# A change to a kernel

A Trainium2 kernel in raw Bass. Each change is traced through the code before it is run; then its result is given, and at the end why.

## The inputs

From the reference program:

~~~python
kernel_name = 'mk_cond_resid_d4_seqx_r2_b9a6c9'
~~~

The reference program's inputs, by name, type and shape:

~~~text
x: float32 [128, 128, 2048]
cond_128: float32 [128, 128]
fside_S_0: float32 [128]
L0_cond_weight: float32 [128, 32, 9]
L0_cond_c_weight: float32 [128, 128]
L1_cond_W0: float32 [128, 128]
L1_cond_b0: float32 [128]
L1_cond_W1: float32 [128, 128]
L1_cond_b1: float32 [128]
L1_cond_W2: float32 [128, 8]
L1_cond_b2: float32 [8]
L1_cond_weight: float32 [8, 128, 128, 1]
L1_cond_bias_k: float32 [8, 128]
L2_cond_W0: float32 [128, 128]
L2_cond_b0: float32 [128]
L2_cond_W1: float32 [128, 128]
L2_cond_b1: float32 [128]
L2_cond_W2: float32 [128, 8]
L2_cond_b2: float32 [8]
L2_cond_weight: float32 [8, 128, 128, 1]
L2_cond_bias_k: float32 [8, 128]
L3_cond_weight: float32 [128, 32, 9]
L3_cond_c_weight: float32 [128, 128]
~~~

## The kernel

This version passes the check below. Parts that the changes do not touch are left out, as marked.

~~~python
import concourse.bass as bass
from concourse import mybir
from contextlib import ExitStack
def cond_resid_kernel(nc: bass.Bass, a, out):
    f32, f32r = mybir.dt.float32, mybir.dt.float32r
    ALU, ACT, AX = mybir.AluOpType, mybir.ActivationFunctionType, mybir.AxisListType
    B, C, L = a["x"].shape
    GROUP = a["W0"].shape[0]
    TAPS = a["W0"].shape[1] // C
    G = C // GROUP
    PH = C // GROUP
    N = L // PH
    BLK = (PH + TAPS - 1) // PH
    HALO = BLK // 2
    K = a["e0"].shape[0]
    KI = K + 1
    DMA = 16
    ODD = 2
    ctx = ExitStack()
    with ctx:
        def sb(name, shape, dt=f32):
            return ctx.enter_context(nc.sbuf_tensor(name, shape, dt))
        def sem(name):
            return ctx.enter_context(nc.semaphore(name))
        x_in = sb("x_in", [C, ODD, L])
        x_ch = sb("x_ch", [C, PH, N])
        x_ph = sb("x_ph", [C, G, N])
        x_hi = sb("x_hi", [C, G, N + 2 * HALO], f32r)
        x_lo = sb("x_lo", [C, G, N + 2 * HALO], f32r)
        x1_ph = sb("x1_ph", [C, G, N])
        x1_ch = sb("x1_ch", [C, PH, N])
        x1_hi = sb("x1_hi", [C, PH, N], f32r)
        x1_lo = sb("x1_lo", [C, PH, N], f32r)
        x3_ch = sb("x3_ch", [C, PH, N])
        x3_ph = sb("x3_ph", [C, G, N])
        x3_hi = sb("x3_hi", [C, G, N + 2 * HALO], f32r)
        x3_lo = sb("x3_lo", [C, G, N + 2 * HALO], f32r)
        x4_ph = sb("x4_ph", [C, G, N])
        x4_ch = sb("x4_ch", [C, PH, N])
        x_out = sb("x_out", [C, ODD, L])
        band = [x_out[:, l, 0:BLK * PH * C].rearrange("r (j g o) -> r j g o", j=BLK * PH, g=G)
                for l in range(2)]
        w_hi = [sb(f"w_hi{l}", [C, BLK, G, C], f32r) for l in range(2)]
        w_lo = [sb(f"w_lo{l}", [C, BLK, G, C], f32r) for l in range(2)]
        expert = [sb(f"expert{l}", [C, KI, C]) for l in range(2)]
        mix = [sb(f"mix{l}", [C, B, KI]) for l in range(2)]
        weighted = sb("weighted", [C, KI, C])
        mixed = [sb(f"mixed{l}", [C, C]) for l in range(2)]
        m_t = sb("m_t", [C, C])
        m_hi = sb("m_hi", [C, C], f32r)
        m_lo = sb("m_lo", [C, C], f32r)
        bias1 = sb("bias1", [C, B])
        bias_l = [sb(f"bias_l{l}", [C, B]) for l in range(2)]
        bias4_ch = sb("bias4_ch", [C, B])
        bias4 = sb("bias4", [C, G, B])
        bias3 = sb("bias3", [C, B])
        carried = sb("carried", [C, B])
# ... lines 58 to 60 left out
        ones = sb("ones", [C, C])
        in_rank = sb("in_rank", [C, GROUP])
        spread_cq = sb("spread_cq", [C, GROUP, PH])
        in_group = sb("in_group", [C, G])
        b2 = sb("b2", [1, 2, K])
        bias_k = sb("bias_k", [K, 2, C])
        top = [sb(f"top{l}", [B, 1]) for l in range(2)]
        total = [sb(f"total{l}", [B, 1]) for l in range(2)]
        share = [sb(f"share{l}", [B, 1]) for l in range(2)]
        att = [sb(f"att{l}", [B, KI]) for l in range(2)]
        att_t = [sb(f"att_t{l}", [K, B]) for l in range(2)]
        att_diag = [t[0:B, :, :].rearrange("p g n -> p (g n)")[:, 0:B * KI] for t in (x1_ch, x4_ch)]
        expert_t = x3_ph[:, :, :].rearrange("p g n -> p (g n)")[:, 0:K * C].rearrange(
            "p (k c) -> p k c", k=K)
        vec_part = x3_ch[:, :, :].rearrange("p q n -> p (q n)")[:, 0:B * K].rearrange(
            "p (b k) -> p b k", k=K)
        spare = x3_ph[:, G // 2:, :].rearrange("p g n -> p (g n)")
        small = spare[:, 0:a["small"].shape[1]]
        columns = iter(range(small.shape[1]))
        def take(width):
            first = [next(columns) for _ in range(width)][0]
            return small[:, first:first + width]
        cond_t, side = take(B), take(1)
        w0, w1, cw, w2, b0, b1 = ([take(width) for l in range(2)] for width in (C, C, C, K, 1, 1))
        spare = x3_ch[:, PH // 2:, :].rearrange("p q n -> p (q n)")
        h1, h2 = ([spare[:, (2 * n + l) * B:(2 * n + l + 1) * B] for l in range(2)] for n in range(2))
        bias4_g = x4_ph[:, 0, 0:G * B].rearrange("p (g b) -> p g b", g=G)
        pair = [ctx.enter_context(nc.psum_tensor(f"pair{n}", [C, 2, N], f32)) for n in range(2)]
        quad = ctx.enter_context(nc.psum_tensor("quad", [C, PH, N], f32))
        bank = [pair[0][:, 0, :], pair[0][:, 1, :], *(quad[:, n, :] for n in range(PH)),
                pair[1][:, 0, :], pair[1][:, 1, :]]
        conv_bank = bank[0:2]
        mid_bank = quad
        m_ps = bank[6][:, 0:C]
        vec_ps = pair[1][:, :, 0:K // 2 * B]
        small_loaded = sem("small_operands_loaded")
        rows_loaded = sem("b2_and_bias_k_loaded")
        experts_loaded = sem("experts_loaded")
        expert_t_loaded = sem("transposed_experts_loaded")
        taps_placed = [sem(f"conv_taps_placed{l}") for l in range(2)]
# ... lines 101 to 133 left out
        x_loaded = [sem(f"x_loaded{n}") for n in range(ODD)]
        x_cut = sem("x_half_cut_in_phases")
        x_moved = sem("x_moved_to_phase_rows")
        x_hi_ready = sem("x_high_ready")
        x_lo_ready = sem("x_low_ready")
        conv1_done = sem("conv1_group_done")
        x1_ready = sem("x1_group_evacuated")
        x1_moved = sem("x1_moved_to_channel_rows")
        mix_ready = sem("mixed_matrices_ready")
        m_done = sem("middle_matrix_in_psum")
        m_ready = sem("middle_matrix_in_sbuf")
        m_split = sem("middle_matrix_split")
        bias3_ready = sem("x3_bias_ready")
        x1_high = sem("x1_phase_high_ready")
        x1_split = sem("x1_phase_split")
        mid_done = sem("middle_phase_done")
        x3_ready = sem("x3_half_evacuated")
        x3_moved = [sem(f"x3_group{g}_moved_to_phase_rows") for g in range(G)]
        x3_high = sem("x3_group_high_ready")
        x3_split = sem("x3_group_split")
        bias4_ready = sem("bias4_ready")
        conv4_done = sem("conv4_group_done")
# ... lines 156 to 159 left out
        ALL_ZEROED = 2 + 4 * 2
        THIRDS = 3
        THIRD = B * KI // THIRDS
        def wait(eng, s, value):
            if not (isinstance(value, int) and value <= 0):
                eng.wait_ge(s, value)
        block = ctx.enter_context(nc.Block())
        @block.sync
        def _(sp):
            def load(b, slot):
                sp.dma_start(x_in[:, slot, :], a["x"][b, :, :]).then_inc(x_loaded[slot], DMA)
            def move_x(b):
                for g in range(G):
                    sp.dma_start(x_ph[:, g, :], x_ch[GROUP * g:GROUP * (g + 1), :, :]
                                 ).then_inc(x_moved, DMA)
            def move_x1(b, g):
                sp.wait_ge(x1_ready, G * b + g + 1)
                sp.dma_start(x1_ch[GROUP * g:GROUP * (g + 1), :, :], x1_ph[:, g, :]
                             ).then_inc(x1_moved, DMA)
            def move_x4(b, g):
                if g == 0:
                    wait(sp, x_joined, 2 * b)
                sp.wait_ge(x4_ready, G * b + g + 1)
                sp.dma_start(x4_ch[GROUP * g:GROUP * (g + 1), :, :], x4_ph[:, g, :]
                             ).then_inc(x4_moved, DMA)
            def store(b, slot):
                sp.dma_start(out[b, :, :], x_out[:, slot, :]).then_inc(x_stored[slot], DMA)
            def move_x3(b):
                sp.wait_ge(x3_ready, 2 * b + 2)
                for g in range(G):
                    sp.dma_start(x3_ph[:, g, :], x3_ch[GROUP * g:GROUP * (g + 1), :, :]
                                 ).then_inc(x3_moved[g], DMA)
            def step(b, slot, whole=True):
                if whole or b >= 1:
                    move_x3(b - 1)
                move_x1(b, 0)
                if whole or b + 1 < B:
                    move_x(b + 1)
                for g in range(1, G):
                    move_x1(b, g)
                if whole or b + 3 < B:
                    load(b + 3, (slot + 3) % ODD)
                for g in range(G):
                    if g == G - 1 and (whole or b >= 2):
                        store(b - 2, slot)
                    if whole or b >= 1:
                        move_x4(b - 1, g)
            def place_taps(l):
                sp.wait_ge(band_zeroed, l + 1)
                taps = a[f"W{l}"].rearrange("c (k g o) -> c k g o", k=TAPS, g=G)
                for p in range(PH):
                    rows, first = slice(p, PH * (GROUP - 1) + p + 1, PH), PH - 1 - p
                    sp.dma_start(band[l][rows, first:first + TAPS, :, :], taps
                                 ).then_inc(taps_placed[l], DMA)
            load(0, 0)
            place_taps(0)
            sp.wait_ge(x_cut, 2)
            move_x(0)
            sp.dma_start(expert_t, a["e0_t"].rearrange("k r c -> r k c")).then_inc(expert_t_loaded, DMA)
            load(1, 1)
            place_taps(1)
# ... lines 221 to 231 left out
            for g in range(1, G):
                move_x4(B - 1, g)
            sp.wait_ge(x_joined, 2 * B)
            store(B - 1, 1)
            for slot in range(ODD):
                sp.wait_ge(x_stored[slot], DMA * B // ODD)
        @block.gpsimd
        def _(pool):
            pool.memset(band[0][:, :, :, :], 0.0).then_inc(band_zeroed, 1)
            pool.memset(ident[:, :], 0.0).then_inc(zeroed, 1)
            pool.memset(ones[:, :], 1.0).then_inc(zeroed, 1)
            for h in (x_hi, x_lo, x3_hi, x3_lo):
                for edge in (h[:, :, 0:HALO], h[:, :, N + HALO:N + 2 * HALO]):
                    pool.memset(edge.bitcast(f32), 0.0).then_inc(zeroed, 1)
            pool.wait_ge(zeroed, ALL_ZEROED)
            pool.affine_select(out=ident[:, :], in_=ident[:, :], compare_op=ALU.not_equal, fill=1.0,
                               base=0, pattern=[[-1, C]], channel_multiplier=1
                               ).then_inc(ident_ready, 1)
            pool.memset(band[1][:, :, :, :], 0.0).then_inc(band_zeroed, 1)
        @block.scalar
        def _(act):
            def cut(b, slot, turn, half):
                if half == 0:
                    act.wait_ge(x_loaded[slot], DMA * (turn + 1))
                    wait(act, x_moved, DMA * G * b)
                phases = slice(half * PH // 2, (half + 1) * PH // 2)
                nc.scalar.copy(x_ch[:, phases, :],
                               x_in[:, slot, :].rearrange("c (n p) -> c p n", p=PH)[:, phases, :]
                               ).then_inc(x_cut, 1)
            def round_x(b):
                act.wait_ge(x_moved, DMA * G * (b + 1))
                wait(act, conv1_done, G * b)
                nc.scalar.copy(x_hi[:, :, HALO:N + HALO], x_ph[:, :, :]).then_inc(x_hi_ready, 1)
            act.dma_start(small, a["small"]).then_inc(small_loaded, DMA)
            act.dma_start(b2[:, :, :], a["b2"]).then_inc(rows_loaded, DMA)
            act.dma_start(bias_k[:, :, :], a["bias_k"]).then_inc(rows_loaded, DMA)
            for l in range(2):
                act.dma_start(expert[l][:, 0:K, :], a[f"e{l}"].rearrange("k r c -> r k c")
                              ).then_inc(experts_loaded, DMA)
            for half in range(2):
                cut(0, 0, 0, half)
            act.wait_ge(small_loaded, DMA)
            for l in range(2):
                act.wait_ge(h1_done, l + 1)
                nc.scalar.activation(h1[l][:, :], bank[l][:, 0:B], ACT.Gelu, bias=b0[l][:, :]
                                     ).then_inc(h1_ready, 1)
            for l in range(2):
                act.wait_ge(h2_done, l + 1)
                nc.scalar.activation(h2[l][:, :], bank[2 + l][:, 0:B], ACT.Gelu, bias=b1[l][:, :]
                                     ).then_inc(h2_ready, 1)
            for l in range(2):
                act.wait_ge(top_ready, l + 1)
                nc.scalar.activation(att[l][:, 0:K], bank[4 + l][0:B, 0:K], ACT.Exp, bias=top[l][:, :],
                                     accum_out=total[l][:, :]).then_inc(exp_ready, 1)
            act.wait_ge(bias4_done, 1)
            nc.scalar.copy(bias4[:, :, :].rearrange("p g b -> p (g b)"), bank[7][:, 0:G * B]
                           ).then_inc(bias4_all, 1)
            round_x(0)
            for l in range(2):
                for n in range(THIRDS):
                    act.wait_ge(mix_done, THIRDS * l + n + 1)
                    nc.scalar.copy(
                        mix[l][:, :, :].rearrange("p b k -> p (b k)")[:, n * THIRD:(n + 1) * THIRD],
                        bank[2 + n][:, 0:THIRD]).then_inc(mix_copied, 1)
            for l in range(2):
                act.wait_ge(bias_l_done, l + 1)
                nc.scalar.copy(bias_l[l][:, :], bank[l][:, 0:B]).then_inc(bias_l_ready, 1)
            def join(b, slot, turn, half):
                if half == 0:
                    act.wait_ge(x4_moved, DMA * G * (b + 1))
                    wait(act, x_stored[slot], DMA * turn)
                phases = slice(half * PH // 2, (half + 1) * PH // 2)
                nc.scalar.copy(x_out[:, slot, :].rearrange("c (n p) -> c p n", p=PH)[:, phases, :],
                               x4_ch[:, phases, :]).then_inc(x_joined, 1)
            def evacuate_x1(b, g):
                if g == 0:
                    wait(act, x1_moved, DMA * G * b)
                act.wait_ge(conv1_done, G * b + g + 1)
                nc.scalar.copy(x1_ph[:, g, :], conv_bank[g % 2]).then_inc(x1_ready, 1)
            def evacuate_x4(b, g):
                if g == 0:
                    act.wait_ge(bias4_ready, b + 1)
                    wait(act, x4_moved, DMA * G * b)
                act.wait_ge(conv4_done, G * b + g + 1)
                nc.scalar.activation(x4_ph[:, g, :], conv_bank[g % 2], ACT.Identity,
                                     bias=bias4_now[:, g:g + 1]).then_inc(x4_ready, 1)
            def evacuate_x3(b):
                act.wait_ge(bias3_ready, b + 1)
                for half in range(2):
                    act.wait_ge(mid_done, PH * b + PH // 2 * (half + 1))
                    phases = slice(half * PH // 2, (half + 1) * PH // 2)
                    nc.scalar.activation(x3_ch[:, phases, :], mid_bank[:, phases, :], ACT.Identity,
                                         bias=bias3_now[:, :]).then_inc(x3_ready, 1)
            def step(b, slot, turn, first=False, last=False):
                evacuate_x1(b, 0)
                if not first:
                    join(b - 2, slot, turn - 1, 0)
                evacuate_x1(b, 1)
                if not first:
                    join(b - 2, slot, turn - 1, 1)
                evacuate_x1(b, 2)
                evacuate_x1(b, 3)
                for g in range(G):
                    if not (isinstance(b, int) and b == 0):
                        evacuate_x4(b - 1, g)
                    if g == 0 and not (last and slot == 1):
                        round_x(b + 1)
                    if not last and g in (1, 2):
                        cut(b + 2, slot, turn + 1, g - 1)
                evacuate_x3(b)
            for half in range(2):
                cut(1, 1, 0, half)
            for b in range(2 * ODD):
                step(b, b % ODD, b // ODD, first=(b < 2))
                if b == 1:
                    act.wait_ge(w_lo_ready, 2 * PH)
            with act.Fori(2, B // ODD - 1) as i:
                for odd in range(ODD):
# ... lines 350 to 359 left out
        def _(dve):
# ... lines 361 to 369 left out
            for l in range(2):
                nc.vector.tensor_copy(expert[l][:, K, :], ident[:, :]).then_inc(eye_ready, 1)
                nc.vector.memset(att[l][:, K:KI], 1.0).then_inc(eye_ready, 1)
            dve.wait_ge(small_loaded, DMA)
            for l, to in enumerate((bias1, bias4_ch)):
# ... lines 375 to 381 left out
            def low_x(b):
                dve.wait_ge(x_hi_ready, b + 1)
                nc.vector.tensor_tensor(x_lo[:, :, HALO:N + HALO], x_ph[:, :, :],
                                        x_hi[:, :, HALO:N + HALO].bitcast(f32), ALU.subtract
                                        ).then_inc(x_lo_ready, 1)
            def add_residual(l):
                dve.wait_ge(taps_placed[l], DMA * PH)
                for q in range(PH):
                    column = band[l][:, PH * HALO + PH - 1 - q, :, :]
                    same = ident[:, :].rearrange("r (o q) -> r q o", q=PH)[:, q, :]
                    nc.vector.tensor_tensor(column, column,
                                            same.unsqueeze(1).broadcast_to([C, G, GROUP]), ALU.add
                                            ).then_inc(band_ready, 1)
            def columns_of(l, q):
                return (band[l][:, PH - 1 - q:PH * (BLK - 1) + PH - q:PH, :, :],
                        *(w[l][:, :, :, :].rearrange("r m g (o q) -> r q m g o", q=PH)[:, q]
                          for w in (w_hi, w_lo)))
            def high_weights(l):
                dve.wait_ge(band_ready, PH * (l + 1))
                for q in range(PH):
                    whole, high, _ = columns_of(l, q)
                    nc.vector.tensor_copy(high, whole).then_inc(w_hi_ready, 1)
            def low_weights(l):
                dve.wait_ge(w_hi_ready, PH * (l + 1))
                for q in range(PH):
                    whole, high, low = columns_of(l, q)
                    nc.vector.tensor_tensor(low, whole, high.bitcast(f32), ALU.subtract
                                            ).then_inc(w_lo_ready, 1)
# ... lines 410 to 428 left out
            for l in range(2):
                dve.wait_ge(att_t_done, l + 1)
                nc.vector.tensor_copy(att_t[l][:, :], bank[l][0:K, 0:B]).then_inc(att_t_ready, 1)
            def carry_bias(l):
                of, to = ((bias1, carried), (carried, bias3))[l]
                dve.wait_ge(vec_done, l + 1)
                for h in range(2):
                    ks = slice(h * K // 2, (h + 1) * K // 2)
                    nc.vector.tensor_tensor(vec_part[:, :, ks], mix[l][:, :, ks],
                                            vec_ps[:, h, :].rearrange("p (k b) -> p b k", b=B),
                                            ALU.mult).then_inc(vec_weighted, 1)
                dve.wait_ge(vec_weighted, 2 * l + 2)
                nc.vector.tensor_reduce(to[:, :], vec_part, AX.X, ALU.add).then_inc(vec_summed, 1)
                dve.wait_ge(vec_summed, 3 * l + 1)
                nc.vector.tensor_tensor(to[:, :], to[:, :], of[:, :], ALU.add).then_inc(vec_summed, 1)
                dve.wait_ge(vec_summed, 3 * l + 2)
                nc.vector.tensor_tensor(to[:, :], to[:, :], bias_l[l][:, :], ALU.add
                                        ).then_inc(vec_summed, 1)
            def weight_experts(b, l):
                wait(dve, mix_ready, 2 * b + l)
                nc.vector.tensor_tensor(weighted[:, :, :], expert[l][:, :, :],
                                        mix[l][:, b, :].unsqueeze(2).broadcast_to([C, KI, C]),
                                        ALU.mult).then_inc(weighted_ready, 1)
            def sum_experts(b, l):
                dve.wait_ge(weighted_ready, 2 * b + l + 1)
                nc.vector.tensor_reduce(mixed[l][:, :], weighted[:, :, :].rearrange("p k c -> p c k"),
                                        AX.X, ALU.add).then_inc(mix_ready, 1)
            def copy_m(b):
                dve.wait_ge(m_done, b + 1)
                nc.vector.tensor_copy(m_t[:, :], m_ps).then_inc(m_ready, 1)
            def high_m(b):
                dve.wait_ge(m_ready, b + 1)
                nc.vector.tensor_copy(m_hi[:, :], m_t[:, :]).then_inc(m_split, 1)
            def low_m(b):
                dve.wait_ge(m_split, 2 * b + 1)
                nc.vector.tensor_tensor(m_lo[:, :], m_t[:, :], m_hi[:, :].bitcast(f32), ALU.subtract
                                        ).then_inc(m_split, 1)
            def set_bias3(b):
                if isinstance(b, int) and b == 0:
                    dve.wait_ge(vec_summed, 6)
                wait(dve, x3_ready, 2 * b)
                nc.vector.tensor_scalar(bias3_now[:, :], bias3[:, bass.ds(b, 1)], 0.0, None, ALU.add
                                        ).then_inc(bias3_ready, 1)
            def split_x1(b):
                dve.wait_ge(x1_moved, DMA * G * (b + 1))
                for q in range(PH + 1):
                    if q < PH:
                        nc.vector.tensor_copy(x1_hi[:, q, :], x1_ch[:, q, :]).then_inc(x1_high, 1)
                    if q >= 1:
                        dve.wait_ge(x1_high, PH * b + q)
                        nc.vector.tensor_tensor(x1_lo[:, q - 1, :], x1_ch[:, q - 1, :],
                                                x1_hi[:, q - 1, :].bitcast(f32), ALU.subtract
                                                ).then_inc(x1_split, 1)
            def split_x3(b):
                for g in range(G + 1):
                    if g < G:
                        dve.wait_ge(x3_moved[g], DMA * (b + 1))
                        nc.vector.tensor_copy(x3_hi[:, g, HALO:N + HALO], x3_ph[:, g, :]
                                              ).then_inc(x3_high, 1)
                    if g >= 1:
                        dve.wait_ge(x3_high, G * b + g)
                        nc.vector.tensor_tensor(x3_lo[:, g - 1, HALO:N + HALO], x3_ph[:, g - 1, :],
                                                x3_hi[:, g - 1, HALO:N + HALO].bitcast(f32),
                                                ALU.subtract).then_inc(x3_split, 1)
            def set_bias4(b):
                wait(dve, x4_ready, G * b)
                nc.vector.tensor_scalar(bias4_now[:, :], bias4[:, :, b], 0.0, None, ALU.add
                                        ).then_inc(bias4_ready, 1)
            def step(b, last=False):
                copy_m(b)
                if not last:
                    weight_experts(b + 1, 0)
                high_m(b)
                if not last:
                    sum_experts(b + 1, 0)
                low_m(b)
                split_x3(b - 1)
                if not last:
                    weight_experts(b + 1, 1)
                set_bias3(b)
                if not last:
                    sum_experts(b + 1, 1)
                split_x1(b)
                if not last:
                    low_x(b + 1)
                set_bias4(b)
            low_x(0)
            dve.wait_ge(mix_copied, 2 * THIRDS)
            dve.wait_ge(bias4_all, 1)
            dve.wait_ge(bias_l_ready, 2)
            dve.wait_ge(experts_loaded, 2 * DMA)
            weight_experts(0, 0)
            carry_bias(0)
            sum_experts(0, 0)
            weight_experts(0, 1)
            sum_experts(0, 1)
            carry_bias(1)
            copy_m(0)
            weight_experts(1, 0)
            high_m(0)
            sum_experts(1, 0)
            low_m(0)
            weight_experts(1, 1)
            sum_experts(1, 1)
            set_bias3(0)
            split_x1(0)
            low_x(1)
            add_residual(1)
            high_weights(1)
            low_weights(1)
            set_bias4(0)
            with dve.Fori(1, B - 1) as b:
                step(b)
            step(B - 1, last=True)
            split_x3(B - 1)
        @block.tensor
        def _(pe):
            pe.wait_ge(small_loaded, DMA)
            for l in range(2):
                nc.tensor.matmul(bank[l][:, 0:B], w0[l][:, :], cond_t[:, :], start=True, stop=True
                                 ).then_inc(h1_done, 1)
            for l in range(2):
                nc.tensor.matmul(bank[6 + l][:, 0:B], cw[l][:, :], cond_t[:, :], start=True, stop=True
                                 ).then_inc(ctx_done, 1)
            for l in range(2):
# ... lines 554 to 558 left out
            for l in range(2):
                pe.wait_ge(h2_ready, l + 1)
                nc.tensor.matmul(bank[4 + l][0:B, 0:K], h2[l][:, :], w2[l][:, :], start=True, stop=False)
                nc.tensor.matmul(bank[4 + l][0:B, 0:K], ones[0:1, 0:B], b2[:, l, :], start=False,
                                 stop=True).then_inc(score_done, 1)
            pe.wait_ge(bias4_g_ready, 1)
            pe.wait_ge(masks_ready, 3)
# ... lines 566 to 583 left out
            for l in range(2):
                pe.wait_ge(att_t_ready, l + 1)
                nc.tensor.matmul(bank[l][:, 0:B], bias_k[:, l, :], att_t[l][:, :], start=True,
                                 stop=True).then_inc(bias_l_done, 1)
            def expert_vectors(l):
                w, vector = ((expert_t, bias1), (expert[1], carried))[l]
                for k in range(K):
                    mm = nc.tensor.matmul(vec_ps[:, k // (K // 2), k % (K // 2) * B:][:, 0:B],
                                          w[:, k, :], vector[:, :], start=True, stop=True)
                mm.then_inc(vec_done, 1)
            def conv(l, g, hi, lo, done):
                for m in range(BLK):
                    for w, x in ((w_hi, hi), (w_hi, lo), (w_lo, hi)):
                        mm = nc.tensor.matmul(conv_bank[g % 2], w[l][:, m, g, :], x[:, g, m:m + N],
                                              start=(m == 0 and x is hi and w is w_hi),
                                              stop=(m == BLK - 1 and w is w_lo))
                mm.then_inc(done, 1)
            def conv1(b, groups=range(G)):
                pe.wait_ge(x_lo_ready, b + 1)
                for g in groups:
                    if g >= 2:
                        pe.wait_ge(x1_ready, G * b + g - 1)
                    elif isinstance(b, int) and b == 1:
                        pe.wait_ge(x1_ready, g + 3)
                    elif not isinstance(b, int) or b >= 2:
                        pe.wait_ge(x4_ready, G * (b - 2) + g + 3)
                    conv(0, g, x_hi, x_lo, conv1_done)
            def conv4(b, after_x4=False):
                for g in range(G):
                    pe.wait_ge(x3_split, G * b + g + 1)
                    if g >= 2:
                        pe.wait_ge(x4_ready, G * b + g - 1)
                    elif after_x4:
                        pe.wait_ge(x4_ready, G * (b - 1) + g + 3)
                    else:
                        pe.wait_ge(x1_ready, G * (b + 1) + g + 3)
                    conv(1, g, x3_hi, x3_lo, conv4_done)
            def middle_matrix(b):
                pe.wait_ge(mix_ready, 2 * b + 2)
                wait(pe, m_ready, b)
                nc.tensor.matmul(m_ps, mixed[0][:, :], mixed[1][:, :], start=True, stop=True
                                 ).then_inc(m_done, 1)
            def middle(b):
                wait(pe, x3_ready, 2 * b)
                pe.wait_ge(m_split, 2 * b + 2)
                for q in range(PH):
                    pe.wait_ge(x1_split, PH * b + q + 1)
                    for m, x in ((m_hi, x1_hi), (m_hi, x1_lo), (m_lo, x1_hi)):
                        mm = nc.tensor.matmul(mid_bank[:, q, :], m[:, :], x[:, q, :],
                                              start=(m is m_hi and x is x1_hi), stop=(m is m_lo))
                    mm.then_inc(mid_done, 1)
            def step(b):
                middle_matrix(b)
                conv1(b)
                conv4(b - 1)
                middle(b)
            pe.wait_ge(bias4_all, 1)
            pe.wait_ge(expert_t_loaded, DMA)
            expert_vectors(0)
            pe.wait_ge(bias_l_ready, 2)
            pe.wait_ge(w_lo_ready, PH)
            conv1(0, range(G // 2))
            pe.wait_ge(vec_summed, 3)
            pe.wait_ge(experts_loaded, 2 * DMA)
            expert_vectors(1)
            conv1(0, range(G // 2, G))
            pe.wait_ge(vec_weighted, 4)
            middle_matrix(0)
            pe.wait_ge(mix_copied, 2 * THIRDS)
            middle(0)
            middle_matrix(1)
            conv1(1)
            pe.wait_ge(w_lo_ready, 2 * PH)
            conv4(0)
            middle(1)
            with pe.Fori(2, B) as b:
                step(b)
            conv4(B - 1, after_x4=True)
def kernel(**inputs):
    import numpy as np
    import concourse.bacc as bacc
    from concourse.bass_utils import run_bass_kernel_spmd
    def grouped(w):
        out_c, in_c, k = w.shape
        return w.reshape(out_c // in_c, in_c, in_c, k).transpose(2, 3, 0, 1).reshape(in_c, -1)
# ... lines 669 to 685 left out
    for name, x in laid.items():
        x = np.ascontiguousarray(x)
        arrays[f"in_{name}"] = x
        args[name] = nc.dram_tensor(f"in_{name}", x.shape, mybir.dt.from_np(x.dtype),
                                    kind="ExternalInput").ap()
    out = nc.dram_tensor("out", v["x"].shape, mybir.dt.from_np(v["x"].dtype),
# ... lines 692 to 695 left out
~~~

## The check

Each version is built for the chip and then run in the instruction-level simulator with its race detector on. The run must end, and the outputs must be finite and agree with the reference within bounds. A version can fail by a data race, a semaphore race, a deadlock, NaN or inf, wrong values, a read of memory that it has not written, or a refusal by the build. The simulator fills memory that was never written with NaN and refuses most reads of bytes that still belong to an earlier tile.

## Change 1, to the kernel above

~~~diff
--- before.py
+++ after.py
@@ -27,10 +27,8 @@
         x_ph = sb("x_ph", [C, G, N])
         x_hi = sb("x_hi", [C, G, N + 2 * HALO], f32r)
         x_lo = sb("x_lo", [C, G, N + 2 * HALO], f32r)
-        x1_ph = sb("x1_ph", [C, G, N])
-        x1_ch = sb("x1_ch", [C, PH, N])
-        x1_hi = sb("x1_hi", [C, PH, N], f32r)
-        x1_lo = sb("x1_lo", [C, PH, N], f32r)
+        x1_hi = sb("x1_hi", [C, G, N], f32r)
+        x1_lo = sb("x1_lo", [C, G, N], f32r)
         x3_ch = sb("x3_ch", [C, PH, N])
         x3_ph = sb("x3_ph", [C, G, N])
         x3_hi = sb("x3_hi", [C, G, N + 2 * HALO], f32r)
@@ -46,9 +44,9 @@
         mix = [sb(f"mix{l}", [C, B, KI]) for l in range(2)]
         weighted = sb("weighted", [C, KI, C])
         mixed = [sb(f"mixed{l}", [C, C]) for l in range(2)]
-        m_t = sb("m_t", [C, C])
-        m_hi = sb("m_hi", [C, C], f32r)
-        m_lo = sb("m_lo", [C, C], f32r)
+        mixed_rows = sb("mixed_rows", [C, G, PH, GROUP])
+        m_hi = sb("m_hi", [C, G, C], f32r)
+        m_lo = sb("m_lo", [C, G, C], f32r)
         bias1 = sb("bias1", [C, B])
         bias_l = [sb(f"bias_l{l}", [C, B]) for l in range(2)]
         bias4_ch = sb("bias4_ch", [C, B])
@@ -69,7 +67,7 @@
         share = [sb(f"share{l}", [B, 1]) for l in range(2)]
         att = [sb(f"att{l}", [B, KI]) for l in range(2)]
         att_t = [sb(f"att_t{l}", [K, B]) for l in range(2)]
-        att_diag = [t[0:B, :, :].rearrange("p g n -> p (g n)")[:, 0:B * KI] for t in (x1_ch, x4_ch)]
+        att_diag = [t[0:B, :, :].rearrange("p g n -> p (g n)")[:, 0:B * KI] for t in (x4_ph, x4_ch)]
         expert_t = x3_ph[:, :, :].rearrange("p g n -> p (g n)")[:, 0:K * C].rearrange(
             "p (k c) -> p k c", k=K)
         vec_part = x3_ch[:, :, :].rearrange("p q n -> p (q n)")[:, 0:B * K].rearrange(
@@ -84,14 +82,14 @@
         w0, w1, cw, w2, b0, b1 = ([take(width) for l in range(2)] for width in (C, C, C, K, 1, 1))
         spare = x3_ch[:, PH // 2:, :].rearrange("p q n -> p (q n)")
         h1, h2 = ([spare[:, (2 * n + l) * B:(2 * n + l + 1) * B] for l in range(2)] for n in range(2))
-        bias4_g = x4_ph[:, 0, 0:G * B].rearrange("p (g b) -> p g b", g=G)
+        bias4_g = x3_ch[:, PH // 2 - 1, 0:G * B].rearrange("p (g b) -> p g b", g=G)
         pair = [ctx.enter_context(nc.psum_tensor(f"pair{n}", [C, 2, N], f32)) for n in range(2)]
         quad = ctx.enter_context(nc.psum_tensor("quad", [C, PH, N], f32))
         bank = [pair[0][:, 0, :], pair[0][:, 1, :], *(quad[:, n, :] for n in range(PH)),
                 pair[1][:, 0, :], pair[1][:, 1, :]]
         conv_bank = bank[0:2]
         mid_bank = quad
-        m_ps = bank[6][:, 0:C]
+        m_ps = bank[6].rearrange("p (g o) -> p g o", g=G)
         vec_ps = pair[1][:, :, 0:K // 2 * B]
         small_loaded = sem("small_operands_loaded")
         rows_loaded = sem("b2_and_bias_k_loaded")
@@ -137,15 +135,13 @@
         x_hi_ready = sem("x_high_ready")
         x_lo_ready = sem("x_low_ready")
         conv1_done = sem("conv1_group_done")
-        x1_ready = sem("x1_group_evacuated")
-        x1_moved = sem("x1_moved_to_channel_rows")
+        x1_high = sem("x1_group_high_ready")
+        x1_split = sem("x1_group_split")
         mix_ready = sem("mixed_matrices_ready")
         m_done = sem("middle_matrix_in_psum")
-        m_ready = sem("middle_matrix_in_sbuf")
+        mixed_spread = sem("mixed_matrix_spread_over_phase_rows")
         m_split = sem("middle_matrix_split")
         bias3_ready = sem("x3_bias_ready")
-        x1_high = sem("x1_phase_high_ready")
-        x1_split = sem("x1_phase_split")
         mid_done = sem("middle_phase_done")
         x3_ready = sem("x3_half_evacuated")
         x3_moved = [sem(f"x3_group{g}_moved_to_phase_rows") for g in range(G)]
@@ -169,13 +165,10 @@
             def load(b, slot):
                 sp.dma_start(x_in[:, slot, :], a["x"][b, :, :]).then_inc(x_loaded[slot], DMA)
             def move_x(b):
+                wait(sp, x_lo_ready, b)
                 for g in range(G):
                     sp.dma_start(x_ph[:, g, :], x_ch[GROUP * g:GROUP * (g + 1), :, :]
                                  ).then_inc(x_moved, DMA)
-            def move_x1(b, g):
-                sp.wait_ge(x1_ready, G * b + g + 1)
-                sp.dma_start(x1_ch[GROUP * g:GROUP * (g + 1), :, :], x1_ph[:, g, :]
-                             ).then_inc(x1_moved, DMA)
             def move_x4(b, g):
                 if g == 0:
                     wait(sp, x_joined, 2 * b)
@@ -192,11 +185,10 @@
             def step(b, slot, whole=True):
                 if whole or b >= 1:
                     move_x3(b - 1)
-                move_x1(b, 0)
+                if not whole and b == 0:
+                    sp.wait_ge(x_cut, 4)
                 if whole or b + 1 < B:
                     move_x(b + 1)
-                for g in range(1, G):
-                    move_x1(b, g)
                 if whole or b + 3 < B:
                     load(b + 3, (slot + 3) % ODD)
                 for g in range(G):
@@ -303,11 +295,11 @@
                 phases = slice(half * PH // 2, (half + 1) * PH // 2)
                 nc.scalar.copy(x_out[:, slot, :].rearrange("c (n p) -> c p n", p=PH)[:, phases, :],
                                x4_ch[:, phases, :]).then_inc(x_joined, 1)
-            def evacuate_x1(b, g):
+            def high_x1(b, g):
                 if g == 0:
-                    wait(act, x1_moved, DMA * G * b)
+                    wait(act, mid_done, PH * b)
                 act.wait_ge(conv1_done, G * b + g + 1)
-                nc.scalar.copy(x1_ph[:, g, :], conv_bank[g % 2]).then_inc(x1_ready, 1)
+                nc.scalar.copy(x1_hi[:, g, :], conv_bank[g % 2]).then_inc(x1_high, 1)
             def evacuate_x4(b, g):
                 if g == 0:
                     act.wait_ge(bias4_ready, b + 1)
@@ -323,14 +315,14 @@
                     nc.scalar.activation(x3_ch[:, phases, :], mid_bank[:, phases, :], ACT.Identity,
                                          bias=bias3_now[:, :]).then_inc(x3_ready, 1)
             def step(b, slot, turn, first=False, last=False):
-                evacuate_x1(b, 0)
+                high_x1(b, 0)
                 if not first:
                     join(b - 2, slot, turn - 1, 0)
-                evacuate_x1(b, 1)
+                high_x1(b, 1)
                 if not first:
                     join(b - 2, slot, turn - 1, 1)
-                evacuate_x1(b, 2)
-                evacuate_x1(b, 3)
+                high_x1(b, 2)
+                high_x1(b, 3)
                 for g in range(G):
                     if not (isinstance(b, int) and b == 0):
                         evacuate_x4(b - 1, g)
@@ -392,9 +384,10 @@
                     nc.vector.tensor_tensor(column, column,
                                             same.unsqueeze(1).broadcast_to([C, G, GROUP]), ALU.add
                                             ).then_inc(band_ready, 1)
+            out_rows = ("r m g (q o) -> r q m g o", "r m g (o q) -> r q m g o")
             def columns_of(l, q):
                 return (band[l][:, PH - 1 - q:PH * (BLK - 1) + PH - q:PH, :, :],
-                        *(w[l][:, :, :, :].rearrange("r m g (o q) -> r q m g o", q=PH)[:, q]
+                        *(w[l][:, :, :, :].rearrange(out_rows[l], q=PH)[:, q]
                           for w in (w_hi, w_lo)))
             def high_weights(l):
                 dve.wait_ge(band_ready, PH * (l + 1))
@@ -453,15 +446,18 @@
                 dve.wait_ge(weighted_ready, 2 * b + l + 1)
                 nc.vector.tensor_reduce(mixed[l][:, :], weighted[:, :, :].rearrange("p k c -> p c k"),
                                         AX.X, ALU.add).then_inc(mix_ready, 1)
-            def copy_m(b):
+            def spread_mixed(b):
+                dve.wait_ge(mix_ready, 2 * b + 2)
+                wait(dve, m_done, b)
+                nc.vector.tensor_copy(mixed_rows[:, :, :, :],
+                                      mixed[0][:, :].rearrange("p (g c) -> p g c", g=G).unsqueeze(2)
+                                      .broadcast_to([C, G, PH, GROUP])).then_inc(mixed_spread, 1)
+            def split_m(b):
                 dve.wait_ge(m_done, b + 1)
-                nc.vector.tensor_copy(m_t[:, :], m_ps).then_inc(m_ready, 1)
-            def high_m(b):
-                dve.wait_ge(m_ready, b + 1)
-                nc.vector.tensor_copy(m_hi[:, :], m_t[:, :]).then_inc(m_split, 1)
-            def low_m(b):
+                wait(dve, mid_done, PH * b)
+                nc.vector.tensor_copy(m_hi[:, :, :], m_ps).then_inc(m_split, 1)
                 dve.wait_ge(m_split, 2 * b + 1)
-                nc.vector.tensor_tensor(m_lo[:, :], m_t[:, :], m_hi[:, :].bitcast(f32), ALU.subtract
+                nc.vector.tensor_tensor(m_lo[:, :, :], m_ps, m_hi[:, :, :].bitcast(f32), ALU.subtract
                                         ).then_inc(m_split, 1)
             def set_bias3(b):
                 if isinstance(b, int) and b == 0:
@@ -469,47 +465,45 @@
                 wait(dve, x3_ready, 2 * b)
                 nc.vector.tensor_scalar(bias3_now[:, :], bias3[:, bass.ds(b, 1)], 0.0, None, ALU.add
                                         ).then_inc(bias3_ready, 1)
-            def split_x1(b):
-                dve.wait_ge(x1_moved, DMA * G * (b + 1))
-                for q in range(PH + 1):
-                    if q < PH:
-                        nc.vector.tensor_copy(x1_hi[:, q, :], x1_ch[:, q, :]).then_inc(x1_high, 1)
-                    if q >= 1:
-                        dve.wait_ge(x1_high, PH * b + q)
-                        nc.vector.tensor_tensor(x1_lo[:, q - 1, :], x1_ch[:, q - 1, :],
-                                                x1_hi[:, q - 1, :].bitcast(f32), ALU.subtract
-                                                ).then_inc(x1_split, 1)
-            def split_x3(b):
-                for g in range(G + 1):
-                    if g < G:
-                        dve.wait_ge(x3_moved[g], DMA * (b + 1))
-                        nc.vector.tensor_copy(x3_hi[:, g, HALO:N + HALO], x3_ph[:, g, :]
-                                              ).then_inc(x3_high, 1)
-                    if g >= 1:
-                        dve.wait_ge(x3_high, G * b + g)
-                        nc.vector.tensor_tensor(x3_lo[:, g - 1, HALO:N + HALO], x3_ph[:, g - 1, :],
-                                                x3_hi[:, g - 1, HALO:N + HALO].bitcast(f32),
-                                                ALU.subtract).then_inc(x3_split, 1)
+            def low_x1(b, g):
+                dve.wait_ge(x1_high, G * b + g + 1)
+                nc.vector.tensor_tensor(x1_lo[:, g, :], conv_bank[g % 2], x1_hi[:, g, :].bitcast(f32),
+                                        ALU.subtract).then_inc(x1_split, 1)
+            def high_x3(b, g):
+                dve.wait_ge(x3_moved[g], DMA * (b + 1))
+                nc.vector.tensor_copy(x3_hi[:, g, HALO:N + HALO], x3_ph[:, g, :]).then_inc(x3_high, 1)
+            def low_x3(b, g):
+                dve.wait_ge(x3_high, G * b + g + 1)
+                nc.vector.tensor_tensor(x3_lo[:, g, HALO:N + HALO], x3_ph[:, g, :],
+                                        x3_hi[:, g, HALO:N + HALO].bitcast(f32), ALU.subtract
+                                        ).then_inc(x3_split, 1)
             def set_bias4(b):
                 wait(dve, x4_ready, G * b)
                 nc.vector.tensor_scalar(bias4_now[:, :], bias4[:, :, b], 0.0, None, ALU.add
                                         ).then_inc(bias4_ready, 1)
+            def mix_experts(b):
+                weight_experts(b, 0)
+                sum_experts(b, 0)
+                weight_experts(b, 1)
+                sum_experts(b, 1)
+                spread_mixed(b)
             def step(b, last=False):
-                copy_m(b)
-                if not last:
-                    weight_experts(b + 1, 0)
-                high_m(b)
-                if not last:
-                    sum_experts(b + 1, 0)
-                low_m(b)
-                split_x3(b - 1)
-                if not last:
-                    weight_experts(b + 1, 1)
+                split_m(b)
+                low_x1(b, 0)
+                low_x1(b, 1)
+                high_x3(b - 1, 0)
+                low_x3(b - 1, 0)
+                low_x1(b, 2)
+                high_x3(b - 1, 1)
+                low_x3(b - 1, 1)
+                low_x1(b, 3)
+                high_x3(b - 1, 2)
+                low_x3(b - 1, 2)
+                high_x3(b - 1, 3)
+                low_x3(b - 1, 3)
                 set_bias3(b)
                 if not last:
-                    sum_experts(b + 1, 1)
-                split_x1(b)
-                if not last:
+                    mix_experts(b + 1)
                     low_x(b + 1)
                 set_bias4(b)
             low_x(0)
@@ -523,15 +517,12 @@
             weight_experts(0, 1)
             sum_experts(0, 1)
             carry_bias(1)
-            copy_m(0)
-            weight_experts(1, 0)
-            high_m(0)
-            sum_experts(1, 0)
-            low_m(0)
-            weight_experts(1, 1)
-            sum_experts(1, 1)
+            spread_mixed(0)
+            split_m(0)
+            for g in range(G):
+                low_x1(0, g)
             set_bias3(0)
-            split_x1(0)
+            mix_experts(1)
             low_x(1)
             add_residual(1)
             high_weights(1)
@@ -540,7 +531,9 @@
             with dve.Fori(1, B - 1) as b:
                 step(b)
             step(B - 1, last=True)
-            split_x3(B - 1)
+            for g in range(G):
+                high_x3(B - 1, g)
+                low_x3(B - 1, g)
         @block.tensor
         def _(pe):
             pe.wait_ge(small_loaded, DMA)
@@ -602,9 +595,9 @@
                 pe.wait_ge(x_lo_ready, b + 1)
                 for g in groups:
                     if g >= 2:
-                        pe.wait_ge(x1_ready, G * b + g - 1)
+                        pe.wait_ge(x1_split, G * b + g - 1)
                     elif isinstance(b, int) and b == 1:
-                        pe.wait_ge(x1_ready, g + 3)
+                        pe.wait_ge(x1_split, g + 3)
                     elif not isinstance(b, int) or b >= 2:
                         pe.wait_ge(x4_ready, G * (b - 2) + g + 3)
                     conv(0, g, x_hi, x_lo, conv1_done)
@@ -616,22 +609,29 @@
                     elif after_x4:
                         pe.wait_ge(x4_ready, G * (b - 1) + g + 3)
                     else:
-                        pe.wait_ge(x1_ready, G * (b + 1) + g + 3)
+                        pe.wait_ge(x1_split, G * (b + 1) + g + 3)
                     conv(1, g, x3_hi, x3_lo, conv4_done)
             def middle_matrix(b):
-                pe.wait_ge(mix_ready, 2 * b + 2)
-                wait(pe, m_ready, b)
-                nc.tensor.matmul(m_ps, mixed[0][:, :], mixed[1][:, :], start=True, stop=True
-                                 ).then_inc(m_done, 1)
+                pe.wait_ge(mixed_spread, b + 1)
+                wait(pe, m_split, 2 * b)
+                for g in range(G):
+                    mm = nc.tensor.matmul(m_ps[:, g, :],
+                                          mixed_rows[:, g, :, :].rearrange("i q c -> i (q c)"),
+                                          mixed[1][:, :], start=True, stop=True)
+                mm.then_inc(m_done, 1)
             def middle(b):
                 wait(pe, x3_ready, 2 * b)
                 pe.wait_ge(m_split, 2 * b + 2)
-                for q in range(PH):
-                    pe.wait_ge(x1_split, PH * b + q + 1)
+                pe.wait_ge(x1_split, G * (b + 1))
+                for g in range(G):
                     for m, x in ((m_hi, x1_hi), (m_hi, x1_lo), (m_lo, x1_hi)):
-                        mm = nc.tensor.matmul(mid_bank[:, q, :], m[:, :], x[:, q, :],
-                                              start=(m is m_hi and x is x1_hi), stop=(m is m_lo))
-                    mm.then_inc(mid_done, 1)
+                        for q in range(PH):
+                            rows = slice(GROUP * q, GROUP * (q + 1))
+                            mm = nc.tensor.matmul(mid_bank[:, q, :], m[rows, g, :], x[rows, g, :],
+                                                  start=(g == 0 and m is m_hi and x is x1_hi),
+                                                  stop=(g == G - 1 and m is m_lo))
+                            if g == G - 1 and m is m_lo:
+                                mm.then_inc(mid_done, 1)
             def step(b):
                 middle_matrix(b)
                 conv1(b)
@@ -646,9 +646,9 @@
             pe.wait_ge(vec_summed, 3)
             pe.wait_ge(experts_loaded, 2 * DMA)
             expert_vectors(1)
-            conv1(0, range(G // 2, G))
             pe.wait_ge(vec_weighted, 4)
             middle_matrix(0)
+            conv1(0, range(G // 2, G))
             pe.wait_ge(mix_copied, 2 * THIRDS)
             middle(0)
             middle_matrix(1)
~~~

### Trace

1. Hunks in order.
 - Drops `x1_ph`, `x1_ch`; `x1_hi`/`x1_lo` become `[C, G, N]`.
 - Drops `m_t`; adds `mixed_rows`; `m_hi`/`m_lo` become `[C, G, C]`.
 - `att_diag[0]` moves to `x4_ph`; `bias4_g` moves to `x3_ch[:, 1]`; `m_ps` becomes all of bank 6.
 - Semaphores: `x1_ready`, `x1_moved`, `m_ready` go; `mixed_spread` comes; `x1_high`, `x1_split` count groups.
 - SP: `move_x` waits on `x_lo_ready`; `move_x1` goes; step 0 waits `x_cut` 4.
 - ACT: `high_x1` replaces `evacuate_x1`.
 - DVE: `out_rows` per layer; `spread_mixed`, `split_m`, `low_x1`, `high_x3`, `low_x3`, `mix_experts`; new step order.
 - PE: conv waits on `x1_split`; four-part `middle_matrix`; row-sliced `middle`; `conv1(0, 2..3)` moves after `middle_matrix(0)`.

2. Sizes. The step bodies name groups 0..3, and `m_ps` needs N/G = C, so G = PH = 4; with one bank per N, N = 512, C = 128, GROUP = 32. SBUF falls by 16 KiB for the two x1 buffers and grows by about 4.5 KiB for the matrices, so space closes.

3. Does the middle still compute the same product? Layer 0 weights now write columns `(q o)`, so conv1 emits row 32q+o for channel 32g+o, phase q. The residual acts in `band`, before this permutation, on input rows `(o q)`, which are unchanged. `mixed_rows[i,g,q,o]` is `mixed[0][i,32g+o]`, so `m_ps[32q+o, g, c']` = M[32g+o, c']. `middle` multiplies `m[rows, g, :]` with `x[rows, g, :]` over rows 32q..32q+31 and sums over g: the full 128 channels for phase q. Layer 1 keeps `(o q)`, while x4 still leaves through the unchanged `move_x4`. The values agree.

4. PSUM accumulation in `middle`. For each q, `start` is true only at g=0, m_hi, x1_hi, its first matmul in bank 2+q; `stop` only at g=3, m_lo. Row tile q writes only `mid_bank[:, q, :]`, so two row tiles never share a bank, which is the case the Trainium skill's PSUM page forbids. `mid_done` comes four times per batch, in q order; the TensorE page says matmuls start and end in program order, so 4b+2 means phases 0 and 1 are finished.

5. `middle_matrix` issues four `start=True, stop=True` matmuls at columns 128g of bank 6. Does the later start destroy earlier blocks? It clears bits, not data (PSUM page), and no block accumulates with another. Bank 6 also held `vec_ps`: `pe.wait_ge(vec_weighted, 4)` still precedes `middle_matrix(0)`.

6. Operand legality. `low_x1` and the low part of `split_m` take one PSUM and one SBUF input. Outputs are 4-byte SBUF tiles in f32r, the type rounded into by the existing copies. Slices start at partitions 0, 32, 64, 96 with 32 rows, legal row-tile positions. The Trainium skill does not say anything that bars f32r there; a residual build risk remains.

7. The moved scratch. `bias4_g` at `x3_ch` q=1 may overlap `vec_part` if B*K exceeds 512. DVE waits `bias4_all` 1 before `carry_bias(0)`; that follows ACT's copy of the bias4 matmul, the reader. `h1`/`h2` begin at q=2. `att_diag[0]` in `x4_ph` is read by the mix matmuls; ACT passes `mix_done` before its first `evacuate_x4`, which writes `x4_ph`. The write of `att_diag` and of `bias4_g` is in left-out lines under the same names. Both lifetimes close.

8. The start order. PE: `expert_vectors(0)`, conv1(0) groups 0,1 (no x1 wait), `vec_summed` 3, `expert_vectors(1)`, `vec_weighted` 4, `middle_matrix(0)` on `mixed_spread` 1. DVE: `carry_bias(1)`, `spread_mixed(0)` (`mix_ready` 2), `split_m(0)` on `m_done` 1, then `low_x1(0,0)` on `x1_high` 1. PE then takes group 2 at `x1_split` 1. Had the group 2,3 convs stayed before `middle_matrix(0)`, DVE in `split_m(0)` and PE would block each other; the move avoids it. ACT reaches `high_x1(0,0)` after `cut(1)`, which needs only `load(1,1)` and `x_moved` 64.

9. Removed SP waits. `move_x1` formerly held back `move_x(b+1)` and `load(b+3)`.
 - Is `x_ch` cut? At b=0, `x_cut` 4 covers `cut(0)` and `cut(1)`. For b≥1, `move_x3(b-1)` waits `x3_ready` 2b, from ACT's step b-1, in which `cut(b+1)` precedes `evacuate_x3`; ACT is strict FIFO.
 - Is `x_ph` free? `x_lo_ready` b+1 means `low_x(b)` finished, itself after `round_x(b)`.
 - `load(b+3)` overwrites the slot read by `cut(b+1)`: same waits.
 - `store(b-2)` follows `move_x4(b-1,0)` with `x_joined` 2(b-1), so join(b-2) is complete.

10. Middle trip b=5. DVE `split_m(5)`: `m_done` 6, `mid_done` 20. PE: `middle_matrix(5)` needs `mixed_spread` 6 (DVE step 4) and `m_split` 10. conv1 g=0 needs `x4_ready` 15, g=2 needs `x1_split` 21, which is `low_x1(5,0)`. DVE takes `low_x1(5,0)`, `(5,1)`, then x3 group 0 of batch 4, then `low_x1(5,2)` and so on. conv4(4) g=0 needs `x3_split` 17 and `x1_split` 23 (`low_x1(5,2)`); g=2 needs `x4_ready` 17, from ACT after its `high_x1(5,3)`. `low_x(6)` needs `round_x(6)`, after `evacuate_x4(4,0)` and `x_moved` 448; SP's `move_x(6)` needs `x_lo_ready` 6, from DVE step 4. No cycle.

11. Reuse hazards. `x1_hi`: `mid_done` 4b. `x1_lo`, `m_hi`, `m_lo`: the same wait in `split_m`. Conv banks are rewritten only after `x1_split`, which follows ACT's read too, and DVE reads after `x1_high`, so ACT and DVE never read one bank together. `mixed_rows`: `m_done` b. `mixed[1]`: `mix_experts(b+1)` follows `split_m(b)`, hence `m_done` b+1. `x3_hi`/`x3_lo`: `mid_done` 4b comes after conv4(b-2) in PE order. `x3_ch` and `x3_ph`: `set_bias3(b)` follows `low_x3(b-1, 3)`, and `evacuate_x3(b)` waits for it.

12. Last trip. `step(B-1, last=True)` skips the mix; the tail splits x3 of B-1 after `x3_moved`, which follows `middle(B-1)` and so conv4(B-2). conv4(B-1) waits `x4_ready` 4(B-2)+g+3. All increments exist. SP's tail is partly left out (lines 221 to 231), but the diff leaves those lines alone.

13. Weighing. No fault was found in values, counts or lifetimes. The riskiest new access is the DVE re-read of `conv_bank` after ACT's copy, closed by `x1_high` before it and PE's `x1_split` waits after it. What remains is a build rule on row-tiled f32r matmuls. The forecast is a pass.

Verdict before the run: it passes the check (chance of passing: 83 in 100).

### Result

The version passed the check. It also gave the right result on a Trainium2 chip.

## Why change 1 passed

A near version deadlocked:

~~~text
DeadlockException: Deadlock detected!
simulate(): machine quiescent with 53 timeline(s) still parked — deadlock:
  core 0 I-1067: parked on SemWait { wait: SyncWait { sync_type: semaphore, id: 147, ant_name: Some("x1_group_split"), wait_mode: sem_ge_imm, wait_value: Some(1), wait_reg: None }, receive_overhead_ns: 29 }
  core 0 I-1085: parked on D
~~~

From that version to this one:

~~~diff
--- before.py
+++ after.py
@@ -647,7 +647,7 @@
             pe.wait_ge(experts_loaded, 2 * DMA)
             expert_vectors(1)
-            conv1(0, range(G // 2, G))
             pe.wait_ge(vec_weighted, 4)
             middle_matrix(0)
+            conv1(0, range(G // 2, G))
             pe.wait_ge(mix_copied, 2 * THIRDS)
             middle(0)
~~~

The start order on PE and DVE is where this rewrite could most easily have hung. `conv1` now waits on `x1_split`, which DVE raises in `low_x1`. Before the change it waited on `x1_ready`, which ACT raised in `evacuate_x1`, with no wait there on DVE. For batch 0 and g = 2 the wait is `pe.wait_ge(x1_split, G * b + g - 1)`, value 1. On DVE `low_x1(0, 0)` stands behind `split_m(0)`, whose `dve.wait_ge(m_done, b + 1)` needs `middle_matrix(0)`, a PE instruction.

In this version `middle_matrix(0)` is issued before `conv1(0, range(G // 2, G))`. It needs only `vec_weighted` 4 and `mixed_spread` 1, which DVE gives before `split_m(0)`. So `m_done` reaches 1, DVE gets to `low_x1(0, 0)`, and the wait for 1 is met.

The near version differs only in that line's place: the convolutions stand first. PE then waits for `x1_split` 1, DVE for `m_done` 1, and neither can move. The message prints I-1067 parked on `x1_group_split` with wait value 1. In the code only this g = 2 wait of batch 0 asks for 1. The cut-off second entry, I-1085, names no semaphore. The deciding rule is from the code: PE and DVE each take these waits in program order.

The trace in hindsight. Step 8 decided it: it found the block of PE and DVE that the near version shows, and the move that prevents it. One step is false as worded. Step 11 says "Conv banks are rewritten only after `x1_split`"; for batch 2 onward `conv1` groups 0 and 1 wait on `x4_ready`, as do `conv4` groups 2 and 3, since those banks then hold conv4 output. Its conclusion stands. Step 13 calls the DVE re-read of `conv_bank` the riskiest access; the only failure shown lies in the start order. The build and chip run settle the doubt of step 6 on row-sliced f32r matmuls for this kernel. Step 7 rested on left-out writes of `att_diag` and `bias4_g`, step 12 on a partly unseen SP tail; both passed.

To carry over. When a change hands the release of a PSUM bank to another engine, list what that engine must pass before its first release, and check that none of it is issued by the waiting engine after the wait.
